# A change to a kernel

A Trainium2 kernel in Tile. Each change is traced through the code before it is run; then its result is given, and at the end why.

## The reference

~~~python
import numpy as np
import jax
import jax.numpy as jnp
def _softmax(x, axis=-1):
    return jax.nn.softmax(x, axis=axis)
def _gelu(x):
    return jax.nn.gelu(x, approximate=True)
def _silu(x):
    return jax.nn.silu(x)
def _sigmoid(x):
    return jax.nn.sigmoid(x)
def _layernorm(x, axis=-1, eps=1e-05):
    m = jnp.mean(x, axis=axis, keepdims=True)
    v = jnp.var(x, axis=axis, keepdims=True)
    return (x - m) / jnp.sqrt(v + eps)
def _scatter_add(tgt, idx, src, axis=0):
    return tgt.at[idx].add(src)
def _segment_sum(src, seg, n):
    return jax.ops.segment_sum(src, seg, n)
kernel_name = 'mk_seq_postln_d1_jaxref_r4_8a79c0'
def setup_inputs(seed: int=0):
    np.random.seed(seed)
    _w = jnp.asarray
    def _L0_attn_setup():
        import jax, jax.numpy as jnp
        import numpy as np
        from functools import partial
        B_, L_, H_, DIN_, K_, N_, R_ = (2, 512, 256, 512, 4, 16, 64)
        def _selective_scan(x, delta, A, Bm, Cm, D):
            dA = jnp.exp(jnp.einsum('bld,dn->bldn', delta, A))
            dBx = jnp.einsum('bld,bln->bldn', delta * x, Bm)
            b, l, d, n = dA.shape
            def step(z, inp):
                dA_t, dBx_t, c_t = inp
                z = dA_t * z + dBx_t
                y = jnp.einsum('bdn,bn->bd', z, c_t)
                return (z, y)
            z0 = jnp.zeros((b, d, n), x.dtype)
            _, ys = jax.lax.scan(step, z0, (jnp.moveaxis(dA, 1, 0), jnp.moveaxis(dBx, 1, 0), jnp.moveaxis(Cm, 1, 0)))
            y = jnp.moveaxis(ys, 0, 1)
            return y + x * D
        key = jax.random.key(seed)
        ks = jax.random.split(key, 9)
        s = lambda f: 1.0 / f ** 0.5
        A = jnp.tile(jnp.arange(1, N_ + 1, dtype=jnp.float32)[None, :], (DIN_, 1))
        return {'hidden_states': jax.random.normal(ks[0], (B_, L_, H_), jnp.float32), 'w_in': jax.random.normal(ks[1], (2 * DIN_, H_), jnp.float32) * s(H_), 'w_conv': jax.random.normal(ks[2], (DIN_, 1, K_), jnp.float32) * s(DIN_), 'w_xproj': jax.random.normal(ks[3], (R_ + 2 * N_, DIN_), jnp.float32) * s(DIN_), 'w_dt': jax.random.normal(ks[4], (DIN_, R_), jnp.float32) * s(R_), 'b_dt': jnp.zeros((DIN_,), jnp.float32), 'A_log': jnp.log(A), 'D': jnp.ones((DIN_,), jnp.float32), 'w_out': jax.random.normal(ks[5], (H_, DIN_), jnp.float32) * s(DIN_)}
    _L0_attn_in = _L0_attn_setup()
    def _L0_ffn_setup():
        import jax, jax.numpy as jnp
        import numpy as np
        NUM_HEADS = 16
        TOP_K = 2
        key = jax.random.key(seed)
        ks = jax.random.split(key, 5)
        B, S, D, E = (4, 512, 256, 8)
        scale = 0.02
        return {'x': jax.random.normal(ks[0], (B, S, D), dtype=jnp.float32), 'W_qkv': jax.random.normal(ks[1], (D, 3 * D), dtype=jnp.float32) * scale, 'b_qkv': jnp.zeros((3 * D,), dtype=jnp.float32), 'W_gate': jax.random.normal(ks[2], (D, E), dtype=jnp.float32) * scale, 'b_gate': jnp.zeros((E,), dtype=jnp.float32), 'W_experts': jax.random.normal(ks[3], (E, D, D), dtype=jnp.float32) * scale, 'b_experts': jnp.zeros((E, D), dtype=jnp.float32)}
    _L0_ffn_in = _L0_ffn_setup()
    _d = {'L0_attn_hidden_states': _L0_attn_in['hidden_states'], 'L0_attn_w_in': _L0_attn_in['w_in'], 'L0_attn_w_conv': _L0_attn_in['w_conv'], 'L0_attn_w_xproj': _L0_attn_in['w_xproj'], 'L0_attn_w_dt': _L0_attn_in['w_dt'], 'L0_attn_b_dt': _L0_attn_in['b_dt'], 'L0_attn_A_log': _L0_attn_in['A_log'], 'L0_attn_D': _L0_attn_in['D'], 'L0_attn_w_out': _L0_attn_in['w_out'], 'L0_ffn_W_qkv': _L0_ffn_in['W_qkv'], 'L0_ffn_b_qkv': _L0_ffn_in['b_qkv'], 'L0_ffn_W_gate': _L0_ffn_in['W_gate'], 'L0_ffn_b_gate': _L0_ffn_in['b_gate'], 'L0_ffn_W_experts': _L0_ffn_in['W_experts'], 'L0_ffn_b_experts': _L0_ffn_in['b_experts']}
    _x0 = _d['L0_attn_hidden_states']
    _d['L0_attn_hidden_states'] = jax.random.normal(jax.random.fold_in(jax.random.key(seed), 1), (8, 1024, 256), dtype=_x0.dtype)
    del _x0
    return _d
def reference(L0_attn_hidden_states, L0_attn_w_in, L0_attn_w_conv, L0_attn_w_xproj, L0_attn_w_dt, L0_attn_b_dt, L0_attn_A_log, L0_attn_D, L0_attn_w_out, L0_ffn_W_qkv, L0_ffn_b_qkv, L0_ffn_W_gate, L0_ffn_b_gate, L0_ffn_W_experts, L0_ffn_b_experts):
    def _L0_attn_ref(hidden_states, w_in, w_conv, w_xproj, w_dt, b_dt, A_log, D, w_out):
        import jax, jax.numpy as jnp
        import numpy as np
        from functools import partial
        B_, L_, H_, DIN_, K_, N_, R_ = (2, 512, 256, 512, 4, 16, 64)
        def _selective_scan(x, delta, A, Bm, Cm, D):
            dA = jnp.exp(jnp.einsum('bld,dn->bldn', delta, A))
            dBx = jnp.einsum('bld,bln->bldn', delta * x, Bm)
            b, l, d, n = dA.shape
            def step(z, inp):
                dA_t, dBx_t, c_t = inp
                z = dA_t * z + dBx_t
                y = jnp.einsum('bdn,bn->bd', z, c_t)
                return (z, y)
            z0 = jnp.zeros((b, d, n), x.dtype)
            _, ys = jax.lax.scan(step, z0, (jnp.moveaxis(dA, 1, 0), jnp.moveaxis(dBx, 1, 0), jnp.moveaxis(Cm, 1, 0)))
            y = jnp.moveaxis(ys, 0, 1)
            return y + x * D
        b, l, h = hidden_states.shape
        d_in, n = A_log.shape
        hs_res = hidden_states @ w_in.T
        hs, res = (hs_res[..., :d_in], hs_res[..., d_in:])
        xc = jnp.moveaxis(hs, 1, 2)
        xc = jax.lax.conv_general_dilated(xc, w_conv, window_strides=(1,), padding=[(K_ - 1, 0)], dimension_numbers=('NCH', 'OIH', 'NCH'), feature_group_count=d_in)
        hs = jax.nn.silu(jnp.moveaxis(xc, 1, 2))
        A = -jnp.exp(A_log)
        x_dbl = hs @ w_xproj.T
        dt, Bm, Cm = (x_dbl[..., :R_], x_dbl[..., R_:R_ + n], x_dbl[..., R_ + n:])
        delta = jax.nn.softplus(dt @ w_dt.T + b_dt)
        y = _selective_scan(hs, delta, A, Bm, Cm, D)
        y = y * jax.nn.silu(res)
        return y @ w_out.T
    def _L0_ffn_ref(x, W_qkv, b_qkv, W_gate, b_gate, W_experts, b_experts):
        import jax, jax.numpy as jnp
        import numpy as np
        NUM_HEADS = 16
        TOP_K = 2
        B, S, D = x.shape
        H = NUM_HEADS
        hd = D // H
        E = W_gate.shape[-1]
        qkv = (x @ W_qkv + b_qkv).reshape(B, S, 3, H, hd)
        q, k, v = (qkv[:, :, 0], qkv[:, :, 1], qkv[:, :, 2])
        attn = jnp.einsum('bqhd,bkhd->bhqk', q, k) / jnp.sqrt(jnp.asarray(hd, x.dtype))
        attn = jax.nn.softmax(attn, axis=-1)
        attn_out = jnp.einsum('bhqk,bkhd->bqhd', attn, v).reshape(B, S, D)
        gate = jax.nn.softmax(x @ W_gate + b_gate, axis=-1)
        top_g, top_i = jax.lax.top_k(gate, TOP_K)
        combine = jnp.sum(jax.nn.one_hot(top_i, E, dtype=x.dtype) * top_g[..., None], axis=2)
        expert_out = jnp.einsum('bsd,edf->bsef', x, W_experts) + b_experts
        moe_out = jnp.einsum('bsef,bse->bsf', expert_out, combine)
        return attn_out + moe_out
    x = L0_attn_hidden_states
    x = _layernorm(x + _L0_attn_ref(x, L0_attn_w_in, L0_attn_w_conv, L0_attn_w_xproj, L0_attn_w_dt, L0_attn_b_dt, L0_attn_A_log, L0_attn_D, L0_attn_w_out), axis=-1)
    x = _layernorm(x + _L0_ffn_ref(x, L0_ffn_W_qkv, L0_ffn_b_qkv, L0_ffn_W_gate, L0_ffn_b_gate, L0_ffn_W_experts, L0_ffn_b_experts), axis=-1)
    return x
_drawn_inputs = setup_inputs
def setup_inputs(seed=0):
    import zlib
    import numpy as np
    out = dict(_drawn_inputs(seed))
    spreads = {'L0_attn_b_dt': (0.0, 2.0),
     'L0_attn_D': (1.0, 0.6),
     'L0_ffn_b_qkv': (0.0, 0.1),
     'L0_ffn_b_gate': (0.0, 0.1),
     'L0_ffn_b_experts': (0.0, 0.329)}
    factors = {'L0_attn_w_xproj': 8.0,
     'L0_attn_w_dt': 8.0,
     'L0_attn_A_log': 28.819,
     'L0_ffn_W_qkv': 5.679}
    for name, (base, spread) in spreads.items():
        noise = np.random.default_rng([zlib.crc32(name.encode()), seed]).standard_normal(out[name].shape)
        drawn = base * np.exp(spread * noise) if base else spread * noise
        out[name] = jnp.asarray(drawn.astype(out[name].dtype))
    for name, factor in factors.items():
        out[name] = (out[name] * factor).astype(out[name].dtype)
    return out
~~~

## The kernel

This version passes the check below. Parts that the changes do not touch are left out, as marked.

~~~python
from contextlib import ExitStack
import concourse.bass as bass
import concourse.tile as tile
from concourse import mybir
from concourse._compat import with_exitstack
from concourse.masks import make_identity
F32 = mybir.dt.float32
F32R = mybir.dt.float32r
AF = mybir.ActivationFunctionType
ALU = mybir.AluOpType
AX = mybir.AxisListType
PSUM = bass.MemoryType.PSUM
DRAM = bass.MemoryType.DRAM
P = 128
H = 256
DIN = 512
NS = 16
R = 64
KC = 4
CH = DIN // P
HK = H // P
LT = 512
NH = 16
HD = 16
NE = 8
EPS = 1e-5
def step(gen):
    if gen is not None:
        next(gen, None)
def drain(gen):
    if gen is not None:
        for _ in gen:
            pass
SLOTS = """
ph1 e12 ph2 e13 ph3 e14 e15 po0
po1 po2 po3 - - pc0 pc1 -
- - - yt0 yt1 pr0 pr1 pg
- q0 q1 v0 v1 pc2 pc3 q2
- px0 px1 q3 e0 pd0 pd1 gt
- e1 bi0 e2 bi1 pd2 pd3 e3
- e4 e5 e6 - pr2 pr3 e7
- e8 e9 pt0 pt1 e10 e11 ph0
""".split()
@with_exitstack
def scan_moe_layer(
    ctx, tc, ident, x, w_in, w_conv, w_x, w_dt, b_dt, a_log, d_skip, w_out, sel, rep,
    w_gate, b_gate, w_exp, b_exp, w_qkv, b_qk, acc, qk, v,
):
    nc = tc.nc
    NB, L, _ = x.shape
    NSTEP = L // LT
    TT = LT // P
    NM, NR, ND = 4, 4, 32
    ORDER = (0, 2, 1, 3)
    wp = ctx.enter_context(tc.tile_pool(name="s_w", bufs=1))
    p1 = ctx.enter_context(tc.tile_pool(name="s_1", bufs=1))
    p2 = ctx.enter_context(tc.tile_pool(name="s_2", bufs=2))
    p4 = ctx.enter_context(tc.tile_pool(name="s_4", bufs=4))
    p5 = ctx.enter_context(tc.tile_pool(name="s_5", bufs=5))
    p6 = ctx.enter_context(tc.tile_pool(name="s_6", bufs=6))
    ps_y = ctx.enter_context(tc.tile_pool(name="s_psy", bufs=1, space=PSUM))
    ps_a = ctx.enter_context(tc.tile_pool(name="s_psa", bufs=3, space=PSUM))
    ps_b = ctx.enter_context(tc.tile_pool(name="s_psb", bufs=1, space=PSUM))
    ps_m = ctx.enter_context(tc.tile_pool(name="s_psm", bufs=3, space=PSUM))
    dp = ctx.enter_context(tc.tile_pool(name="s_dram", bufs=2, space=DRAM))
    steps = [(b, s) for b in range(NB) for s in range(NSTEP)]
    NSTEPS, QUADS = len(steps), CH * 4
    K = NSTEPS * QUADS
    work = [{} for _ in steps]
    quads = {}
    def load_x(i, tag):
        b, s = steps[i]
        pool = p1 if tag == "xp" else p2
        t = work[i][tag] = pool.tile([P, TT, H], F32, tag=tag, name=f"{tag}_{b}_{s}")
        nc.sync.dma_start(t, x[b, s * LT : (s + 1) * LT, :].rearrange("(t p) h -> p t h", p=P))
    load_x(0, "xp")
    wi = wp.tile([P, HK, 2 * DIN], F32, name="wi")
    nc.sync.dma_start(wi, w_in.rearrange("(k p) d -> p k d", p=P))
    wc = wp.tile([P, CH, NR], F32, name="wc")
    nc.sync.dma_start(wc, w_conv)
    sl = wp.tile([P, ND], F32, name="sl")
    nc.sync.dma_start(sl, sel)
    wx = wp.tile([P, CH, R + 48], F32, name="wx")
    nc.vector.memset(wx, 0.0)
    wxr = w_x.rearrange("(c p) r -> p c r", p=P)
    nc.sync.dma_start(wx[:, :, 0 : R + NS], wxr[:, :, 0 : R + NS])
    nc.sync.dma_start(wx[:, :, R + 32 : R + 48], wxr[:, :, R + NS : R + 2 * NS])
    wd = wp.tile([R, DIN], F32, name="wd")
    nc.sync.dma_start(wd, w_dt)
    bd = wp.tile([P, CH], F32, name="bd")
    nc.sync.dma_start(bd, b_dt)
    dd = wp.tile([P, CH], F32, name="dd")
    nc.sync.dma_start(dd, d_skip)
    am = wp.tile([P, CH, 4, NR], F32, name="am")
    nc.sync.dma_start(am.rearrange("p c g r -> p (c g r)"), a_log)
    wo = wp.tile([P, CH, H], F32, name="wo")
    nc.sync.dma_start(wo, w_out.rearrange("(c p) h -> p c h", p=P))
    rp = wp.tile([R + NS, 2, P], F32, name="rp")
    nc.sync.dma_start(rp[R : R + NS].rearrange("n g p -> n (g p)"), rep)
    cw = wp.tile([P, CH, NR, ND], F32, name="cw")
    for c in range(CH):
        for r in range(NR):
            nc.vector.tensor_scalar_mul(cw[:, c, r, :], sl, wc[:, c, r : r + 1])
    amf = am.rearrange("p c g r -> p (c g r)")
    nc.scalar.activation(amf, amf, AF.Exp)
    nc.vector.tensor_scalar_mul(amf, amf, -1.0)
    dg = wp.tile([P, CH, P], F32, name="dg")
    for c in range(CH):
        nc.vector.tensor_scalar_mul(dg[:, c, :], ident, dd[:, c : c + 1])
    half = wp.tile([P, TT], F32, name="half")
    nc.gpsimd.memset(half, -0.5)
    zero = wp.tile([P, KC - 1], F32, name="zero")
    nc.gpsimd.memset(zero, 0.0)
    wg = wp.tile([P, HK, NE], F32, name="wg")
    nc.sync.dma_start(wg, w_gate.rearrange("(k p) e -> p k e", p=P))
    bg = wp.tile([1, NE], F32, name="bg")
    nc.sync.dma_start(bg, b_gate.unsqueeze(0))
    one = wp.tile([1, P], F32, name="one")
    nc.gpsimd.memset(one, 1.0)
    be = rp[0:NE].rearrange("n g p -> n (g p)")
    nc.sync.dma_start(be, b_exp)
    wr = wp.tile([P, HK, 3 * H], F32, name="wr")
    nc.sync.dma_start(wr, w_qkv.rearrange("(k p) f -> p k f", p=P))
    bqk = wp.tile([P, 2, HK], F32, name="bqk")
    nc.sync.dma_start(bqk, b_qk)
    lower = wp.tile([P, NE, NE], F32, name="lower")
    nc.gpsimd.memset(lower, 1.0)
    nc.gpsimd.affine_select(
        out=lower, in_=lower, compare_op=ALU.is_gt, fill=0.0, base=0,
        pattern=[[1, NE], [-1, NE]], channel_multiplier=0,
    )
    state = wp.tile([P, CH, 4, NR], F32, name="state")
    def bank(name):
        return ps_m.tile([P, LT], F32, tag="mm", name=name)
    def transposed(name, xt, k):
        pt = bank(name)
        for t in range(TT):
            nc.tensor.transpose(pt[:, t * P : (t + 1) * P], xt[:, t, k * P : (k + 1) * P], ident)
        return pt
    def unit_pt(i, k):
        o = work[i]
        pt = transposed(f"pt_{i}_{k}", o["xp"], k)
        if k == 0:
            o["xT"] = p1.tile([P, HK, LT], F32, tag="xT", name=f"xT_{i}")
        yield 2, lambda: nc.scalar.copy(o["xT"][:, k, :], pt)
    def project(name, i, col):
        pr = bank(name)
        for k in range(HK):
            nc.tensor.matmul(pr, wi[:, k, col : col + P], work[i]["xT"][:, k, :], start=(k == 0), stop=(k == HK - 1))
        return pr
    def load_taps(i, c):
        b, s = steps[i]
        t = work[i]["hx", c] = p2.tile([P, NR, LT], F32, tag="hx", name=f"hx_{i}_{c}")
        src = work[i]["hd", c].rearrange("(r d) t -> d r t", d=ND)
        for k in range(KC):
            nc.sync.dma_start(t[ND * k : ND * k + ND], src[:, :, s * LT + k : s * LT + k + LT])
    def unit_ph(i, c):
        b, s = steps[i]
        o = work[i]
        ph = project(f"ph_{i}_{c}", i, c * P)
        hd = work[i - 1]["hd", c] if s else dp.tile([P, KC - 1 + L], F32, tag=f"hd{c}", name=f"hd_{b}_{c}")
        o["hd", c] = hd
        def read():
            hs = p4.tile([P, LT], F32, tag="st", name=f"hs_{i}_{c}")
            nc.scalar.copy(hs, ph)
            if s == 0:
                nc.sync.dma_start(hd[:, 0 : KC - 1], zero)
            nc.sync.dma_start(hd[:, KC - 1 + s * LT : KC - 1 + (s + 1) * LT], hs)
            if c < 2:
                load_taps(i, c)
        yield 2, read
    def unit_pc(i, c):
        o = work[i]
        pc = o["pc", c] = bank(f"pc_{i}_{c}")
# ... lines 175 to 179 left out
        def read():
            for d in (c - 1, c):
                o["u", d] = p6.tile([P, LT], F32, tag="u", name=f"u_{i}_{d}")
                nc.scalar.activation(o["u", d], o.pop(("pc", d)), AF.Silu)
        if c % 2:
            yield 2, read
    def unit_px(i, j):
# ... lines 187 to 189 left out
        px = o["px"]
        for c in (2 * j, 2 * j + 1):
            nc.tensor.matmul(px[: R + 48, :], wx[:, c, :], o["u", c], start=(c == 0), stop=(c == CH - 1))
        def read():
            xd = o["xd"] = p2.tile([R + 48, LT], F32, tag="xd", name=f"xd_{i}")
            nc.scalar.copy(xd, px[: R + 48, :])
            bc = o["bc"] = dp.tile([2, NS, LT], F32, tag="bc", name=f"bc_{i}")
            for a in range(2):
                nc.sync.dma_start(bc[a], xd[R + 32 * a : R + 32 * a + NS, :])
        if j:
            yield 2, read
    def unit_pd(i, c):
        o = work[i]
        pd = o["pd", c] = bank(f"pd_{i}_{c}")
        nc.tensor.matmul(pd, wd[:, c * P : (c + 1) * P], o["xd"][0:R, :], start=True, stop=True)
        def read():
            for d in (c - 1, c):
                du = p2.tile([P, 2, LT], F32, tag="du", name=f"du_{i}_{d}")
                nc.scalar.activation(du[:, 0, :], o.pop(("pd", d)), AF.Softplus, bias=bd[:, d : d + 1])
                nc.gpsimd.tensor_mul(du[:, 1, :], du[:, 0, :], o["u", d])
                dl = o["dl", d] = dp.tile([P, 2, LT], F32, tag=f"dl{d}", name=f"dl_{i}_{d}")
                nc.sync.dma_start(dl, du)
        if c % 2:
            yield 2, read
    def unit_pr(i, c):
        o = work[i]
        o["pr", c] = project(f"pr_{i}_{c}", i, DIN + c * P)
        if c == 0:
            o["g"] = p2.tile([P, CH, LT], F32, tag="g", name=f"g_{i}")
        def read():
            for d in (c - 1, c):
                nc.scalar.activation(o["g"][:, d, :], o.pop(("pr", d)), AF.Silu)
        if c % 2:
            yield 2, read
    def unit_po(i, t):
        o = work[i]
        xt = o["xf"]
        if t == 0:
            for key, shape in (("mv", [P, TT, 2]), ("rs", [P, TT]), ("nm", [P, TT])):
                o[key] = p1.tile(shape, F32, tag=f"ln_{key}", name=f"{key}_s{i}")
# ... lines 230 to 235 left out
        def read():
            nc.vector.tensor_add(xt[:, t, :], po[:, 0:H], xt[:, t, :])
            st = p2.tile([P, 6], F32, tag="ln_st", name=f"st_s{i}_{t}")
            nc.vector.bn_stats(st, xt[:, t, :])
            nc.vector.bn_aggr(mv[:, t, :], st)
        def scale():
            nc.gpsimd.tensor_scalar_add(rs, mv[:, :, 1], EPS)
            nc.gpsimd.tensor_tensor(rs, rs, half, ALU.pow)
            nc.gpsimd.tensor_mul(nm, mv[:, :, 0], rs)
            nc.gpsimd.tensor_scalar_mul(nm, nm, -1.0)
        def apply():
            for j in (t - 1, t):
                nc.scalar.activation(xt[:, j, :], xt[:, j, :], AF.Identity, bias=nm[:, j : j + 1], scale=rs[:, j : j + 1])
        yield 2, read
        if t == TT - 1:
            yield 2, scale
        if t % 2:
            yield 9 - t // 2, apply
    def unit_yt(i, k):
        b, s = steps[i]
        o = work[i]
        pt = transposed(f"yt_{i}_{k}", o["xf"], k)
        if k == 0:
            o["yT"] = p1.tile([P, HK, LT], F32, tag="yT", name=f"yT_{i}")
        def read():
            nc.scalar.copy(o["yT"][:, k, :], pt)
        yield 2, read
    def unit_q(i, n):
        b, s = steps[i]
        o = work[i]
        c, a = divmod(n, 2)
        pq = bank(f"pq_{i}_{n}")
        for k in range(HK):
            nc.tensor.matmul(
                pq, wr[:, k, a * H + c * P : a * H + (c + 1) * P], o["yT"][:, k, :], start=(k == 0), stop=(k == HK - 1)
            )
        def read():
            hi = p4.tile([P, LT], F32R, tag="st", name=f"hi_{i}_{n}")
            lo = p4.tile([P, LT], F32R, tag="st", name=f"lo_{i}_{n}")
            bias = bqk[:, a, c : c + 1]
            nc.scalar.activation(hi, pq, AF.Identity, bias=bias)
            nc.vector.scalar_tensor_tensor(lo, pq, bias, hi.bitcast(F32), ALU.add, ALU.subtract)
            for j, t in ((0, hi), (1, lo)):
                nc.sync.dma_start(qk[b][c][a, :, j, s * LT : (s + 1) * LT], t.bitcast(F32))
        yield 2, read
    def unit_v(i, t2):
        b, s = steps[i]
        o = work[i]
        pv = bank(f"pv_{i}_{t2}")
        for j in range(2):
            t = 2 * t2 + j
            for k in range(HK):
                nc.tensor.matmul(
                    pv[:, j * H : (j + 1) * H], o["yT"][:, k, t * P : (t + 1) * P], wr[:, k, 2 * H :],
                    start=(k == 0), stop=(k == HK - 1),
                )
        def read():
            t = p4.tile([P, LT], F32, tag="st", name=f"v_{i}_{t2}")
            nc.scalar.copy(t, pv)
            rows = slice(s * LT + 2 * t2 * P, s * LT + 2 * (t2 + 1) * P)
            nc.sync.dma_start(
                v[b][rows, :].rearrange("(t p) h -> p t h", p=P), t.rearrange("p (t h) -> p t h", t=2)
            )
        yield 2, read
    def unit_pg(i, _):
        o = work[i]
        pg = bank(f"pg_{i}")[:, 0 : TT * NE].rearrange("p (t e) -> p t e", e=NE)
        for t in range(TT):
            for k in range(HK):
                nc.tensor.matmul(
                    pg[:, t, :], o["yT"][:, k, t * P : (t + 1) * P], wg[:, k, :], start=(k == 0), stop=False
                )
            nc.tensor.matmul(pg[:, t, :], one, bg, start=False, stop=True)
        full = [P, TT, NE, NE]
        lg = p1.tile([P, TT, NE], F32, tag="lg", name=f"lg_{i}")
        mx = p1.tile([P, TT], F32, tag="gmx", name=f"gmx_{i}")
        ex = p1.tile([P, TT, NE], F32, tag="gex", name=f"gex_{i}")
        sm = p1.tile([P, TT, 1], F32, tag="gsm", name=f"gsm_{i}")
        pairs = p1.tile([P, 2] + full[1:], F32, tag="gp", name=f"gp_{i}")
        gt, eq = pairs[:, 0], pairs[:, 1]
        rk = p1.tile([P, TT, NE], F32, tag="grk", name=f"grk_{i}")
        cb = o["cb"] = p1.tile([P, TT, NE], F32, tag="gcb", name=f"gcb_{i}")
        def logits():
            nc.scalar.copy(lg, pg)
            nc.vector.tensor_reduce(mx, pg, AX.X, ALU.max, negate=True)
        def compare():
            for t in range(TT):
                nc.scalar.activation(ex[:, t, :], pg[:, t, :], AF.Exp, bias=mx[:, t : t + 1], accum_out=sm[:, t, :])
            other = lg.unsqueeze(2).to_broadcast(full)
            own = pg.unsqueeze(3).to_broadcast(full)
            nc.vector.tensor_tensor(gt, other, own, ALU.is_gt)
            nc.vector.tensor_tensor(eq, other, own, ALU.is_equal)
        def ties():
            nc.vector.reciprocal(sm, sm)
            nc.gpsimd.tensor_mul(eq, eq, lower.unsqueeze(1).to_broadcast(full))
            nc.gpsimd.tensor_add(gt, gt, eq)
        def rank():
            nc.vector.tensor_reduce(rk, gt, AX.X, ALU.add)
        def chosen():
            nc.gpsimd.tensor_scalar(rk, rk, 1.5, None, ALU.is_lt)
            nc.gpsimd.tensor_mul(ex, ex, sm.to_broadcast([P, TT, NE]))
            nc.gpsimd.tensor_mul(cb, rk, ex)
        yield 2, logits
# ... lines 339 to 342 left out
    def unit_gt(i, _):
        o = work[i]
        pc = bank(f"pgt_{i}")
        for t in range(TT):
            nc.tensor.matmul(pc[:NE, t * P : (t + 1) * P], o["cb"][:, t, :], ident, start=True, stop=True)
        def read():
            o["cT"] = p1.tile([NE, LT], F32, tag="gp", name=f"gcT_{i}")
            nc.scalar.copy(o["cT"], pc[:NE, :])
        yield 2, read
    def unit_bi(i, t2):
        o = work[i]
        pe = bank(f"pbi_{i}_{t2}").rearrange("p (e f) -> p e f", e=2)
        for j in range(2):
            t = 2 * t2 + j
            nc.tensor.matmul(pe[:, j, :], o["cT"][:, t * P : (t + 1) * P], be, start=True, stop=True)
        xt = o["xf"][:, 2 * t2 : 2 * t2 + 2, :]
        yield 2, lambda: nc.vector.tensor_add(xt, pe, xt)
    weights = {}
    def load_experts(e2):
        t = weights[e2] = p2.tile([P, HK, 2, H], F32, tag="we", name=f"we_{e2}")
        for k in range(HK):
            nc.sync.dma_start(
                t[:, k], w_exp[2 * e2 : 2 * e2 + 2, k * P : (k + 1) * P, :].rearrange("e p f -> p e f")
            )
    def unit_e(i, n):
        b, s = steps[i]
        o = work[i]
        e2, t = divmod(n, TT)
        xt = o["xf"]
        if t == 0:
            load_experts((e2 + 1) % (NE // 2))
        pe = bank(f"pe_{i}_{n}")
        for k in range(HK):
            nc.tensor.matmul(
                pe, o["yT"][:, k, t * P : (t + 1) * P], weights[e2][:, k].rearrange("p e f -> p (e f)"),
                start=(k == 0), stop=(k == HK - 1),
            )
        def read():
            for j in range(2):
                e = 2 * e2 + j
                nc.vector.scalar_tensor_tensor(
                    xt[:, t, :], pe[:, j * H : (j + 1) * H], o["cb"][:, t, e : e + 1], xt[:, t, :], ALU.mult, ALU.add
                )
            if n == 2 * NE - 1:
                nc.sync.dma_start(acc[b][s * LT : (s + 1) * LT, :].rearrange("(t p) h -> p t h", p=P), xt)
        yield 2, read
    ahead = {"pt": unit_pt, "ph": unit_ph, "pc": unit_pc, "px": unit_px, "pd": unit_pd, "pr": unit_pr}
    behind = {
        "po": unit_po, "yt": unit_yt, "pg": unit_pg, "gt": unit_gt, "bi": unit_bi, "e": unit_e,
        "q": unit_q, "v": unit_v,
    }
    due = {}
    def slot(t):
        i, j = divmod(t, len(SLOTS))
        if j == 8 and 0 < i + 2 < NSTEPS:
            load_x(i + 2, "xp")
        if j == 2 and 0 < i <= NSTEPS:
            load_x(i - 1, "xf")
        for read in due.pop(t, ()):
            read()
        name = SLOTS[j].rstrip("0123456789")
        n = int(SLOTS[j][len(name) :] or 0)
        reads = ()
        if name in ahead:
            m = i + 2 if name in ("pt", "ph") and j >= 56 else i + 1
            if 0 <= m < NSTEPS:
                reads = ahead[name](m, n)
        elif name in behind:
            m = i - 2 if name == "e" and j < 16 else i - 1
            if 0 <= m < NSTEPS:
                reads = behind[name](m, n)
        for later, read in reads:
            due.setdefault(t + later, []).append(read)
    def place(k):
        i, cj = divmod(k, QUADS)
        c, j = divmod(cj, 4)
        return i, c, ORDER[j], work[i]
    def copy_b(k):
        i, c, g, o = place(k)
        pb = quads["b", k] = ps_b.tile([P, LT], F32, tag="pb", name=f"pb_{k}")
        nc.tensor.matmul(pb, rp[R : R + NS, g, :], o["xd"][R : R + NS, :], start=True, stop=True)
    def load_bc(i, g):
        o = work[i]
        for a, tag in ((0, "bt"), (1, "ct")):
            if a == 1 or g > 1:
                t = o[tag, g] = p1.tile([P, LT], F32, tag=f"{tag}{g}", name=f"{tag}_{i}_{g}")
                for m in range(NM):
                    row = o["bc"][a, 4 * m + g : 4 * m + g + 1]
                    nc.sync.dma_start(t[ND * m : ND * m + ND], row.to_broadcast([ND, LT]))
    def load_chunk(i, c):
        t = work[i]["ex", c] = p2.tile([P, NR, 2, LT], F32, tag="ex", name=f"ex_{i}_{c}")
        src = work[i].pop(("dl", c)).rearrange("(r d) a t -> d r (a t)", d=ND)
        for m in range(NM):
            nc.sync.dma_start(t[ND * m : ND * m + ND].rearrange("d r a t -> d r (a t)"), src)
    def exp(n):
        k, r = divmod(n, NR)
        if k >= K:
            return
        i, c, g, o = place(k)
        da = quads[k, r] = ps_a.tile([P, LT], F32, tag="da", name=f"da_{n}")
        nc.scalar.activation(da, o["ex", c][:, r, 0, :], AF.Exp, scale=am[:, c, g, r : r + 1])
    def times_b(k):
        if k >= K:
            return
        i, c, g, o = place(k)
        t = quads[k] = p5.tile([P, NR, LT], F32, tag="dz", name=f"dz_{k}")
        full = [P, NR, LT]
        if g < 2:
            nc.vector.tensor_mul(t, o["ex", c][:, :, 1, :], quads.pop(("b", k)).unsqueeze(1).to_broadcast(full))
        else:
            nc.gpsimd.tensor_mul(t, o["ex", c][:, :, 1, :], o["bt", g].unsqueeze(1).to_broadcast(full))
    def times_c(k):
        i, c, g, o = place(k)
        t = quads[k]
        nc.gpsimd.tensor_mul(t, t, o["ct", g].unsqueeze(1).to_broadcast([P, NR, LT]))
    def sum_states(k):
        i, c, g, o = place(k)
        if g == ORDER[0]:
            y = o["y"] = ps_y.tile([P, LT], F32, tag="y", name=f"y_{i}_{c}")
            nc.tensor.matmul(y, dg[:, c, :], o.pop(("u", c)), start=True, stop=True)
        y, t = o["y"], quads.pop(k)
        for r in range(NR):
            nc.tensor.matmul(
                y[ND * r : ND * r + ND, :], sl, t[:, r, :], start=False, stop=True, skip_group_check=True
            )
    def gate(k):
        i, c, g, o = place(k)
        if g == ORDER[-1]:
            nc.vector.tensor_mul(o["g"][:, c, :], o["y"], o["g"][:, c, :])
    eng = mybir.EngineType
    with tc.manual_schedule(engines={eng.PE, eng.Activation, eng.DVE, eng.Pool}):
        for t in range(-len(SLOTS) - 8, 0):
            slot(t)
        load_chunk(0, 0)
        for g in ORDER:
            load_bc(0, g)
        load_chunk(0, 1)
        load_experts(0)
        copy_b(0)
        times_b(0)
        copy_b(2)
        times_b(1)
        exp(0)
        exp(1)
        for k in range(K + 2):
            i, cj = divmod(k, QUADS)
            if cj > 12 and i + 1 < NSTEPS:
                load_bc(i + 1, ORDER[cj - 13])
            if cj == 0 and 0 < i < NSTEPS:
                load_bc(i, ORDER[3])
            for r in range(NR):
                if k < K:
                    _, c, g, _ = place(k)
                    da, t = quads.pop((k, r)), quads[k]
                    nc.vector.tensor_tensor_scan(
                        t[:, r, :], da, t[:, r, :],
                        0.0 if steps[i][1] == 0 else state[:, c, g, r : r + 1], ALU.mult, ALU.add,
                    )
                    exp(NR * k + r + 2)
                if r == 0 and 0 <= k - 2 < K:
                    sum_states(k - 2)
                if r == 1:
                    times_b(k + 2)
                    if cj % 4 == 3 and k // 4 + 2 < CH * NSTEPS:
                        load_chunk(*divmod(k // 4 + 2, CH))
                if r == 2 and 0 <= k - 2 < K:
                    gate(k - 2)
                if r == 3:
                    if k % 2 == 0 and k + 4 < K:
                        copy_b(k + 4)
                    if k < K:
                        if steps[i][1] + 1 < NSTEP:
                            nc.scalar.copy(state[:, c, g, :], quads[k][:, :, LT - 1])
                        times_c(k)
                slot(NR * k + r)
        for t in range(NR * (K + 2), len(SLOTS) * (NSTEPS + 1) + 18):
            slot(t)
@with_exitstack
def attention_layer(ctx, tc, ident, acc_in, qk, v, b_v, out):
    nc = tc.nc
    NB = len(acc_in)
    S = acc_in[0].shape[0]
    NT = S // P
    QB = 512
    NQ = S // QB
    TQ = QB // P
    NP = NH // 2
    HC = P // HD
    KS = 4 * HD
    RING = 3
    LEAD = 24
    TILES = 2 * NT
    PIECES = 18
    VW = HD + 1
    wp = ctx.enter_context(tc.tile_pool(name="a_w", bufs=1))
    p1 = ctx.enter_context(tc.tile_pool(name="a_1", bufs=1))
    p2 = ctx.enter_context(tc.tile_pool(name="a_2", bufs=2))
    p5 = ctx.enter_context(tc.tile_pool(name="a_5", bufs=5))
    ps_s = ctx.enter_context(tc.tile_pool(name="a_pss", bufs=3, space=PSUM))
    ps_a = ctx.enter_context(tc.tile_pool(name="a_psa", bufs=1, space=PSUM))
    ps_m = ctx.enter_context(tc.tile_pool(name="a_psm", bufs=1, space=PSUM))
    bv = wp.tile([P, H], F32, name="bv")
    nc.sync.dma_start(bv, b_v.partition_broadcast(P))
    half = wp.tile([P, NT], F32, name="ahalf")
    nc.gpsimd.memset(half, -0.5)
    vaug = []
    for i in range(2):
        t = wp.tile([P, NT, NH * VW + 32 - VW], F32, name=f"vaug{i}")
# ... lines 551 to 553 left out
    for i in range(RING):
        qmx.append(wp.tile([P, S], F32R, name=f"qmx{i}"))
        kmx.append(wp.tile([P, S], F32R, name=f"kmx{i}"))
        qst.append(wp.tile([KS + 2, 2, S], F32R, name=f"qst{i}"))
        t = wp.tile([KS + 2, 2, S], F32R, name=f"kst{i}")
        nc.gpsimd.memset(t[KS : KS + 2].bitcast(F32), 1.0)
        kst.append(t)
    def load_batch(b, o):
        acc = o["acc"] = p2.tile([P, NT, H], F32, tag="acc", name=f"acc_{b}")
        nc.sync.dma_start(acc, acc_in[b].rearrange("(t p) h -> p t h", p=P))
        vs = p1.tile([P, NT, H], F32, tag="vs", name=f"vs_{b}")
        nc.sync.dma_start(vs, v[b].rearrange("(t p) h -> p t h", p=P))
        va = o["v"] = vaug[b % 2]
        for t in range(NT):
            nc.gpsimd.tensor_add(
                va[:, t, 0 : NH * VW].rearrange("p (h d) -> p h d", d=VW)[:, :, 0:HD],
                vs[:, t, :].rearrange("p (h d) -> p h d", d=HD), bv.rearrange("p (h d) -> p h d", d=HD),
            )
    pairs = [(b, p) for b in range(NB) for p in range(NP)]
    work = [{} for _ in range(NB)]
    def load_rows(i, a, h, n, t):
        b, p = pairs[i]
        c, r = divmod(2 * p, HC)
        rows = qk[b][c][a, HD * (r + h) : HD * (r + h + n)]
        for j in range(2):
            if a == 0:
                nc.sync.dma_start(t[j::2], rows.rearrange("d i s -> (d i) s"))
            else:
                for l in range(2):
                    nc.sync.dma_start(t[2 * l + j :: 4], rows[:, j, :])
    def load_max(i):
        if i < len(pairs):
            for a, t in ((0, qmx[i % RING]), (1, kmx[i % RING])):
                load_rows(i, a, 0, 2, t.bitcast(F32))
    def load_pair(i):
        if i < len(pairs):
            for a, t in ((0, qst[i % RING]), (1, kst[i % RING])):
                for hh in range(2):
                    load_rows(i, a, hh, 1, t[0:KS, hh, :].bitcast(F32))
    def maxima():
        def insert(i, mn):
            pt = ps_m.tile([P, P], F32, tag="mm", name=f"pm_{i}")
            nc.tensor.transpose(pt[:TILES, :], mn, ident)
            mr = p2.tile([TILES, 2, P], F32R, tag="mr", name=f"mr_{i}")
            nc.scalar.copy(mr[:, 0, :], pt[:TILES, :])
            nc.vector.tensor_sub(mr[:, 1, :], pt[:TILES, :], mr[:, 0, :].bitcast(F32))
            for hh in range(2):
                for l in range(2):
                    nc.sync.dma_start(
                        qst[i % RING][KS + l : KS + l + 1, hh, :].bitcast(F32),
                        mr[hh * NT : (hh + 1) * NT, l, :].bitcast(F32),
                    )
        mn = None
        for i, (b, p) in enumerate(pairs):
            qt_, kt_ = qmx[i % RING], kmx[i % RING]
            mh = p2.tile([P, 2, NT, NQ], F32, tag="mh", name=f"mh_{b}_{p}")
            for t in range(NT):
                for kh in range(NQ):
                    s = ps_s.tile([P, 2, QB], F32, tag="s", name=f"sm_{b}_{p}_{t}_{kh}")
# ... lines 613 to 622 left out
            mn = p2.tile([P, TILES], F32, tag="mn", name=f"mn_{b}_{p}")
# ... lines 624 to 629 left out
    def score(n):
        i, m = divmod(n, TILES)
        kt, hh = divmod(m, 2)
        qt_, kt_ = qst[i % RING], kst[i % RING]
        s = ps_s.tile([P, S], F32, tag="s", name=f"sc_{i}_{kt}_{hh}")
        for q in range(NQ):
            cols = slice(q * QB, (q + 1) * QB)
            nc.tensor.matmul(s[:, cols], kt_[:, hh, kt * P : (kt + 1) * P], qt_[:, hh, cols], start=True, stop=True)
        e = live[n] = p5.tile([P, S], F32, tag="es", name=f"es_{i}_{kt}_{hh}")
        nc.scalar.activation(e, s, AF.Exp, scale=HD**-0.5)
        if m == TILES - 1:
            load_pair(i + RING)
    def weigh(n):
# ... lines 643 to 646 left out
        if kt == 0:
            live["av"] = ps_a.tile([P, QB], F32, tag="av", name=f"av_{i}")
# ... lines 649 to 657 left out
        if kt == NT - 1:
            avs = live["avs"] = p2.tile([P, QB], F32, tag="avs", name=f"avs_{i}")
            nc.scalar.copy(avs, av)
    def collect(i):
        b, p = pairs[i]
        avs, acc = live.pop("avs"), work[b]["acc"]
        pt = ps_m.tile([P, TQ, NQ, 2, 32], F32, tag="mm", name=f"pa_{i}")
# ... lines 665 to 668 left out
        rc = p2.tile([P, TQ, NQ, 2, 1], F32, tag="rc", name=f"rc_{i}")
        nc.vector.reciprocal(rc, pt[:, :, :, :, HD : HD + 1])
        ot = p2.tile([P, NQ, TQ, 2, HD], F32, tag="ot", name=f"ot_{i}")
# ... lines 672 to 677 left out
    def normalize(b):
        acc = work[b]["acc"]
        mv = p2.tile([P, NT, 2], F32, tag="ln_mv", name=f"mv_a{b}")
        yield
        for t in range(NT):
            st = p2.tile([P, 6], F32, tag="ln_st", name=f"st_a{b}_{t}")
# ... lines 684 to 686 left out
        rs = p2.tile([P, NT], F32, tag="ln_rs", name=f"rs_a{b}")
# ... lines 688 to 701 left out
    ALL = TILES * len(pairs)
    PER = TILES * NP
    eng = mybir.EngineType
    with tc.manual_schedule(engines={eng.PE, eng.Activation, eng.DVE, eng.Pool}):
        mx = maxima()
# ... lines 707 to 714 left out
        for n in range(ALL + 7):
# ... lines 716 to 724 left out
            done = (n - 6) // TILES - 1
            if (n - 6) % TILES == 0 and 0 <= done < len(pairs):
                collect(done)
                if done % NP == NP - 1:
                    gens.insert(0, normalize(done // NP))
            elif gens and due >= 1.0:
                due = min(due - 1.0, 0.5)
                if next(gens[0], gens) is gens:
# ... lines 733 to 736 left out
def tile_kernel(
    ctx: ExitStack, tc, x, w_in, w_conv, w_x, w_dt, b_dt, a_log, d_skip, w_out, sel, rep,
    w_qkv, b_qk, b_v, w_gate, b_gate, w_exp, b_exp, out,
):
    nc = tc.nc
    cpool = ctx.enter_context(tc.tile_pool(name="const", bufs=1))
    dpool = ctx.enter_context(tc.tile_pool(name="x2", bufs=1, space=DRAM))
    ident = cpool.tile([P, P], F32, name="ident")
    make_identity(nc, ident)
    NB, L, _ = x.shape
    acc = [dpool.tile([L, H], F32, tag=f"acc_{b}", name=f"acc_d{b}") for b in range(NB)]
    qk = [
        [dpool.tile([2, P, 2, L], F32, tag=f"qk_{b}_{c}", name=f"qk_{b}_{c}") for c in range(HK)] for b in range(NB)
    ]
    v = [dpool.tile([L, H], F32, tag=f"v_{b}", name=f"v_d{b}") for b in range(NB)]
    scan_moe_layer(
        tc, ident, x, w_in, w_conv, w_x, w_dt, b_dt, a_log, d_skip, w_out, sel, rep,
        w_gate, b_gate, w_exp, b_exp, w_qkv, b_qk, acc, qk, v,
    )
    attention_layer(tc, ident, acc, qk, v, b_v, out)
def kernel(**inputs):
    import numpy as np
    import concourse.bacc as bacc
    from concourse.bass_utils import run_bass_kernel_spmd
    i = {k.removeprefix("L0_attn_").removeprefix("L0_ffn_"): np.asarray(v) for k, v in inputs.items()}
    b_qkv = i["b_qkv"]
    laid = {
        "x": i["hidden_states"],
        "w_in": i["w_in"].T,
        "w_conv": i["w_conv"].reshape(CH, 4, 32, KC).transpose(3, 2, 0, 1).reshape(P, CH, 4),
        "w_x": i["w_xproj"].T,
        "w_dt": i["w_dt"].T,
        "b_dt": i["b_dt"].reshape(CH, P).T,
        "a_log": i["A_log"].reshape(CH, 4, 32, 4, 4).transpose(3, 2, 0, 4, 1).reshape(P, CH * 16),
        "d_skip": i["D"].reshape(CH, P).T,
        "w_out": i["w_out"].T,
        "sel": np.tile(np.eye(32, dtype=np.float32), (4, 1)),
        "rep": np.repeat(np.eye(NS, dtype=np.float32).reshape(NS, 4, 4)[:, :, :2].transpose(0, 2, 1), 32, axis=2).reshape(NS, 2 * P),
        "w_qkv": i["W_qkv"],
        "b_qk": b_qkv[: 2 * H].reshape(2, H // P, P).transpose(2, 0, 1),
        "b_v": b_qkv[2 * H :],
        "w_gate": i["W_gate"],
# ... lines 779 to 784 left out
    for name, a in laid.items():
        a = np.ascontiguousarray(a)
        arrays[f"in_{name}"] = a
        args.append(nc.dram_tensor(f"in_{name}", a.shape, mybir.dt.from_np(a.dtype), kind="ExternalInput").ap())
    out = nc.dram_tensor("out_0", laid["x"].shape, F32, kind="ExternalOutput").ap()
# ... lines 790 to 794 left out
~~~

## The check

Each version is built for the chip and then run in the instruction-level simulator with its race detector on. The run must end, and the outputs must be finite and agree with the reference within bounds. A version can fail by a data race, a semaphore race, a deadlock, NaN or inf, wrong values, a read of memory that it has not written, or a refusal by the build. The simulator fills memory that was never written with NaN and refuses most reads of bytes that still belong to an earlier tile. Tile gives a tile its slot at its first write; tiles of one tag take their slots in the order in which the code first writes them, while other ready work may be reordered; a deadlock over slots is found when the kernel is built.

## Change 1, to the kernel above

~~~diff
--- before.py
+++ after.py
@@ -32,18 +32,18 @@
         for _ in gen:
             pass
 SLOTS = """
-ph1 e12 ph2 e13 ph3 e14 e15 po0
-po1 po2 po3 - - pc0 pc1 -
-- - - yt0 yt1 pr0 pr1 pg
-- q0 q1 v0 v1 pc2 pc3 q2
-- px0 px1 q3 e0 pd0 pd1 gt
-- e1 bi0 e2 bi1 pd2 pd3 e3
-- e4 e5 e6 - pr2 pr3 e7
-- e8 e9 pt0 pt1 e10 e11 ph0
+ph1 e10 ph2 e11 ph3 e12 - po0
+po1 po2 po3 e13 - pc0 pc1 e14
+- e15 - yt0 yt1 pr0 pr1 pg
+- q0 v0 q1 - pc2 pc3 e0
+- px0 px1 v1 q2 pd0 pd1 -
+- q3 gt e1 - pd2 pd3 e2
+- e3 bi0 e4 bi1 pr2 pr3 e5
+- e6 e7 - e8 - e9 ph0
 """.split()
 @with_exitstack
 def scan_moe_layer(
-    ctx, tc, ident, x, w_in, w_conv, w_x, w_dt, b_dt, a_log, d_skip, w_out, sel, rep,
+    ctx, tc, ident, x, x_t, w_in, w_conv, w_x, w_dt, b_dt, a_log, d_skip, w_out, sel,
     w_gate, b_gate, w_exp, b_exp, w_qkv, b_qk, acc, qk, v,
 ):
     nc = tc.nc
@@ -68,18 +68,23 @@
     K = NSTEPS * QUADS
     work = [{} for _ in steps]
     quads = {}
-    def load_x(i, tag):
+    def load_x(i):
         b, s = steps[i]
-        pool = p1 if tag == "xp" else p2
-        t = work[i][tag] = pool.tile([P, TT, H], F32, tag=tag, name=f"{tag}_{b}_{s}")
+        t = work[i]["xf"] = p2.tile([P, TT, H], F32, tag="xf", name=f"xf_{b}_{s}")
         nc.sync.dma_start(t, x[b, s * LT : (s + 1) * LT, :].rearrange("(t p) h -> p t h", p=P))
-    load_x(0, "xp")
+    def load_xt(i):
+        b, s = steps[i]
+        t = work[i]["xT"] = p1.tile([P, HK, LT], F32, tag="xT", name=f"xT_{b}_{s}")
+        nc.sync.dma_start(t, x_t[b, :, s * LT : (s + 1) * LT].rearrange("(k p) t -> p k t", p=P))
     wi = wp.tile([P, HK, 2 * DIN], F32, name="wi")
-    nc.sync.dma_start(wi, w_in.rearrange("(k p) d -> p k d", p=P))
+    wir = w_in.rearrange("(k p) d -> p k d", p=P)
+    load_xt(0)
+    nc.sync.dma_start(wi[:, :, 0:DIN], wir[:, :, 0:DIN])
     wc = wp.tile([P, CH, NR], F32, name="wc")
     nc.sync.dma_start(wc, w_conv)
     sl = wp.tile([P, ND], F32, name="sl")
     nc.sync.dma_start(sl, sel)
+    nc.sync.dma_start(wi[:, :, DIN:], wir[:, :, DIN:])
     wx = wp.tile([P, CH, R + 48], F32, name="wx")
     nc.vector.memset(wx, 0.0)
     wxr = w_x.rearrange("(c p) r -> p c r", p=P)
@@ -95,8 +100,6 @@
     nc.sync.dma_start(am.rearrange("p c g r -> p (c g r)"), a_log)
     wo = wp.tile([P, CH, H], F32, name="wo")
     nc.sync.dma_start(wo, w_out.rearrange("(c p) h -> p c h", p=P))
-    rp = wp.tile([R + NS, 2, P], F32, name="rp")
-    nc.sync.dma_start(rp[R : R + NS].rearrange("n g p -> n (g p)"), rep)
     cw = wp.tile([P, CH, NR, ND], F32, name="cw")
     for c in range(CH):
         for r in range(NR):
@@ -117,7 +120,7 @@
     nc.sync.dma_start(bg, b_gate.unsqueeze(0))
     one = wp.tile([1, P], F32, name="one")
     nc.gpsimd.memset(one, 1.0)
-    be = rp[0:NE].rearrange("n g p -> n (g p)")
+    be = wp.tile([NE, H], F32, name="be")
     nc.sync.dma_start(be, b_exp)
     wr = wp.tile([P, HK, 3 * H], F32, name="wr")
     nc.sync.dma_start(wr, w_qkv.rearrange("(k p) f -> p k f", p=P))
@@ -132,17 +135,6 @@
     state = wp.tile([P, CH, 4, NR], F32, name="state")
     def bank(name):
         return ps_m.tile([P, LT], F32, tag="mm", name=name)
-    def transposed(name, xt, k):
-        pt = bank(name)
-        for t in range(TT):
-            nc.tensor.transpose(pt[:, t * P : (t + 1) * P], xt[:, t, k * P : (k + 1) * P], ident)
-        return pt
-    def unit_pt(i, k):
-        o = work[i]
-        pt = transposed(f"pt_{i}_{k}", o["xp"], k)
-        if k == 0:
-            o["xT"] = p1.tile([P, HK, LT], F32, tag="xT", name=f"xT_{i}")
-        yield 2, lambda: nc.scalar.copy(o["xT"][:, k, :], pt)
     def project(name, i, col):
         pr = bank(name)
         for k in range(HK):
@@ -254,7 +246,9 @@
     def unit_yt(i, k):
         b, s = steps[i]
         o = work[i]
-        pt = transposed(f"yt_{i}_{k}", o["xf"], k)
+        pt = bank(f"yt_{i}_{k}")
+        for t in range(TT):
+            nc.tensor.transpose(pt[:, t * P : (t + 1) * P], o["xf"][:, t, k * P : (k + 1) * P], ident)
         if k == 0:
             o["yT"] = p1.tile([P, HK, LT], F32, tag="yT", name=f"yT_{i}")
         def read():
@@ -265,19 +259,21 @@
         o = work[i]
         c, a = divmod(n, 2)
         pq = bank(f"pq_{i}_{n}")
+        hi = p4.tile([P, LT], F32R, tag="st", name=f"hi_{i}_{n}")
+        lo = p4.tile([P, LT], F32R, tag="st", name=f"lo_{i}_{n}")
+        bias = bqk[:, a, c : c + 1]
         for k in range(HK):
             nc.tensor.matmul(
                 pq, wr[:, k, a * H + c * P : a * H + (c + 1) * P], o["yT"][:, k, :], start=(k == 0), stop=(k == HK - 1)
             )
         def read():
-            hi = p4.tile([P, LT], F32R, tag="st", name=f"hi_{i}_{n}")
-            lo = p4.tile([P, LT], F32R, tag="st", name=f"lo_{i}_{n}")
-            bias = bqk[:, a, c : c + 1]
             nc.scalar.activation(hi, pq, AF.Identity, bias=bias)
+        def rest():
             nc.vector.scalar_tensor_tensor(lo, pq, bias, hi.bitcast(F32), ALU.add, ALU.subtract)
             for j, t in ((0, hi), (1, lo)):
                 nc.sync.dma_start(qk[b][c][a, :, j, s * LT : (s + 1) * LT], t.bitcast(F32))
         yield 2, read
+        yield 3, rest
     def unit_v(i, t2):
         b, s = steps[i]
         o = work[i]
@@ -316,8 +312,8 @@
         rk = p1.tile([P, TT, NE], F32, tag="grk", name=f"grk_{i}")
         cb = o["cb"] = p1.tile([P, TT, NE], F32, tag="gcb", name=f"gcb_{i}")
         def logits():
+            nc.vector.tensor_reduce(mx, pg, AX.X, ALU.max, negate=True)
             nc.scalar.copy(lg, pg)
-            nc.vector.tensor_reduce(mx, pg, AX.X, ALU.max, negate=True)
         def compare():
             for t in range(TT):
                 nc.scalar.activation(ex[:, t, :], pg[:, t, :], AF.Exp, bias=mx[:, t : t + 1], accum_out=sm[:, t, :])
@@ -386,7 +382,7 @@
             if n == 2 * NE - 1:
                 nc.sync.dma_start(acc[b][s * LT : (s + 1) * LT, :].rearrange("(t p) h -> p t h", p=P), xt)
         yield 2, read
-    ahead = {"pt": unit_pt, "ph": unit_ph, "pc": unit_pc, "px": unit_px, "pd": unit_pd, "pr": unit_pr}
+    ahead = {"ph": unit_ph, "pc": unit_pc, "px": unit_px, "pd": unit_pd, "pr": unit_pr}
     behind = {
         "po": unit_po, "yt": unit_yt, "pg": unit_pg, "gt": unit_gt, "bi": unit_bi, "e": unit_e,
         "q": unit_q, "v": unit_v,
@@ -394,25 +390,26 @@
     due = {}
     def slot(t):
         i, j = divmod(t, len(SLOTS))
-        if j == 8 and 0 < i + 2 < NSTEPS:
-            load_x(i + 2, "xp")
+        if j == 56 and 0 < i + 2 < NSTEPS:
+            load_xt(i + 2)
         if j == 2 and 0 < i <= NSTEPS:
-            load_x(i - 1, "xf")
+            load_x(i - 1)
         for read in due.pop(t, ()):
             read()
         name = SLOTS[j].rstrip("0123456789")
         n = int(SLOTS[j][len(name) :] or 0)
         reads = ()
         if name in ahead:
-            m = i + 2 if name in ("pt", "ph") and j >= 56 else i + 1
+            m = i + 2 if j >= 56 else i + 1
             if 0 <= m < NSTEPS:
                 reads = ahead[name](m, n)
         elif name in behind:
-            m = i - 2 if name == "e" and j < 16 else i - 1
+            m = i - 2 if name == "e" and j < 24 else i - 1
             if 0 <= m < NSTEPS:
                 reads = behind[name](m, n)
         for later, read in reads:
             due.setdefault(t + later, []).append(read)
+    LOADS = ((11, 0, 0), (13, 0, 2), (13, 1, 0), (14, 0, 1), (14, 1, 1), (15, 1, 2))
     def place(k):
         i, cj = divmod(k, QUADS)
         c, j = divmod(cj, 4)
@@ -420,15 +417,14 @@
     def copy_b(k):
         i, c, g, o = place(k)
         pb = quads["b", k] = ps_b.tile([P, LT], F32, tag="pb", name=f"pb_{k}")
-        nc.tensor.matmul(pb, rp[R : R + NS, g, :], o["xd"][R : R + NS, :], start=True, stop=True)
-    def load_bc(i, g):
-        o = work[i]
-        for a, tag in ((0, "bt"), (1, "ct")):
-            if a == 1 or g > 1:
-                t = o[tag, g] = p1.tile([P, LT], F32, tag=f"{tag}{g}", name=f"{tag}_{i}_{g}")
-                for m in range(NM):
-                    row = o["bc"][a, 4 * m + g : 4 * m + g + 1]
-                    nc.sync.dma_start(t[ND * m : ND * m + ND], row.to_broadcast([ND, LT]))
+        nc.scalar.copy(pb, o["bt", g])
+    def load_bc(i, a, g):
+        o = work[i]
+        tag = ("bt", "ct")[a]
+        t = o[tag, g] = p1.tile([P, LT], F32, tag=f"{tag}{g}", name=f"{tag}_{i}_{g}")
+        for m in range(NM):
+            row = o["bc"][a, 4 * m + g : 4 * m + g + 1]
+            nc.sync.dma_start(t[ND * m : ND * m + ND], row.to_broadcast([ND, LT]))
     def load_chunk(i, c):
         t = work[i]["ex", c] = p2.tile([P, NR, 2, LT], F32, tag="ex", name=f"ex_{i}_{c}")
         src = work[i].pop(("dl", c)).rearrange("(r d) a t -> d r (a t)", d=ND)
@@ -475,21 +471,26 @@
             slot(t)
         load_chunk(0, 0)
         for g in ORDER:
-            load_bc(0, g)
+            load_bc(0, 0, g)
+        for g in ORDER:
+            load_bc(0, 1, g)
         load_chunk(0, 1)
         load_experts(0)
         copy_b(0)
         times_b(0)
+        times_b(1)
         copy_b(2)
-        times_b(1)
         exp(0)
         exp(1)
         for k in range(K + 2):
             i, cj = divmod(k, QUADS)
-            if cj > 12 and i + 1 < NSTEPS:
-                load_bc(i + 1, ORDER[cj - 13])
+            if i + 1 < NSTEPS:
+                for at, a, j in LOADS:
+                    if cj == at:
+                        load_bc(i + 1, a, ORDER[j])
             if cj == 0 and 0 < i < NSTEPS:
-                load_bc(i, ORDER[3])
+                for a in range(2):
+                    load_bc(i, a, ORDER[3])
             for r in range(NR):
                 if k < K:
                     _, c, g, _ = place(k)
@@ -508,14 +509,14 @@
                 if r == 2 and 0 <= k - 2 < K:
                     gate(k - 2)
                 if r == 3:
-                    if k % 2 == 0 and k + 4 < K:
-                        copy_b(k + 4)
+                    if k % 2 and k + 3 < K:
+                        copy_b(k + 3)
                     if k < K:
                         if steps[i][1] + 1 < NSTEP:
-                            nc.scalar.copy(state[:, c, g, :], quads[k][:, :, LT - 1])
+                            nc.gpsimd.tensor_copy(state[:, c, g, :], quads[k][:, :, LT - 1])
                         times_c(k)
                 slot(NR * k + r)
-        for t in range(NR * (K + 2), len(SLOTS) * (NSTEPS + 1) + 18):
+        for t in range(NR * (K + 2), len(SLOTS) * (NSTEPS + 1) + 20):
             slot(t)
 @with_exitstack
 def attention_layer(ctx, tc, ident, acc_in, qk, v, b_v, out):
@@ -735,7 +736,7 @@
             drain(gens.pop(0))
 @with_exitstack
 def tile_kernel(
-    ctx: ExitStack, tc, x, w_in, w_conv, w_x, w_dt, b_dt, a_log, d_skip, w_out, sel, rep,
+    ctx: ExitStack, tc, x, x_t, w_in, w_conv, w_x, w_dt, b_dt, a_log, d_skip, w_out, sel,
     w_qkv, b_qk, b_v, w_gate, b_gate, w_exp, b_exp, out,
 ):
     nc = tc.nc
@@ -750,7 +751,7 @@
     ]
     v = [dpool.tile([L, H], F32, tag=f"v_{b}", name=f"v_d{b}") for b in range(NB)]
     scan_moe_layer(
-        tc, ident, x, w_in, w_conv, w_x, w_dt, b_dt, a_log, d_skip, w_out, sel, rep,
+        tc, ident, x, x_t, w_in, w_conv, w_x, w_dt, b_dt, a_log, d_skip, w_out, sel,
         w_gate, b_gate, w_exp, b_exp, w_qkv, b_qk, acc, qk, v,
     )
     attention_layer(tc, ident, acc, qk, v, b_v, out)
@@ -762,6 +763,7 @@
     b_qkv = i["b_qkv"]
     laid = {
         "x": i["hidden_states"],
+        "x_t": i["hidden_states"].transpose(0, 2, 1),
         "w_in": i["w_in"].T,
         "w_conv": i["w_conv"].reshape(CH, 4, 32, KC).transpose(3, 2, 0, 1).reshape(P, CH, 4),
         "w_x": i["w_xproj"].T,
@@ -771,7 +773,6 @@
         "d_skip": i["D"].reshape(CH, P).T,
         "w_out": i["w_out"].T,
         "sel": np.tile(np.eye(32, dtype=np.float32), (4, 1)),
-        "rep": np.repeat(np.eye(NS, dtype=np.float32).reshape(NS, 4, 4)[:, :, :2].transpose(0, 2, 1), 32, axis=2).reshape(NS, 2 * P),
         "w_qkv": i["W_qkv"],
         "b_qk": b_qkv[: 2 * H].reshape(2, H // P, P).transpose(2, 0, 1),
         "b_v": b_qkv[2 * H :],
~~~

### Trace

1. The diff, in order.
 - `SLOTS`: still 8 rows of 8. The `pt` units are gone, and `q`, `v`, `gt`, `bi`, `e` move. `ph`, `pc`, `px`, `pd`, `pr`, `po`, `yt`, `pg` keep their places. Touches PSUM tag "mm" (3 banks), `yT`, `cb`, `we`, `xf`.
 - `load_x` serves only `xf`; `load_xt` fills `xT` by DMA from the new input `x_t`; `wi` arrives in two DMAs.
 - `rp` and `rep` go; `be` becomes its own tile.
 - `unit_pt` and `transposed` go; `unit_yt` transposes inline.
 - `unit_q`: `hi` at +2, `lo` and the DMAs at +3.
 - `logits`: the two reads of `pg` swap.
 - `slot`: `load_xt` at j 56, `e` boundary 24.
 - `copy_b`: ScalarE copies `bt` into `pb`. `load_bc` takes `a`, and bt0 and bt1 are added.
 - Preamble order, `LOADS`, `copy_b(k + 3)` at odd k, state copy on GpSimd, tail +20, host layout.

2. Banks of "mm". Does any unit ask for a bank whose reader comes later in program order? Due reads run before the unit of the same slot. Alloc/last read: e15 17/19, yt0 19/21, yt1 20/22, pr0 21/24, pr1 22/24, pg 23, q0 25/28, v0 26/28, q1 27/30, pc2 29/32, pc3 30/32, e0 31/33, px 33/36, v1 35/37, q2 36/39, pd0 and pd1 37,38/40, q3 41/44, gt 42/44, e1 43/45, pd2 and pd3 45,46/48. Third predecessors: pr0 needs e15 (19), q0 needs pr0 (24), pc2 at 29 needs q0 (28), e0 at 31 needs q1 (30), pd0 at 37 needs px (36), pd2 at 45 needs q3 (44). All are in time.

3. Rest of the ring: e3 at 49 needs pd2 (48), bi1 at 52 needs e3 (51), pr2 at 53 needs bi0 (52), e5 at 55 needs bi1 (54), e6 at 57 needs pr2 (56), ph0 at 63 needs e7 (60), ph1 at 64 needs e8 (62), po3 at 74 needs po0 (73), e13 at 75 needs po1 (74), pc0 at 77 needs po2 (75), e15 at 81 needs pc0 (80), yt0 at 83 needs pc1 (80). For `pg`, the third bank after it is asked for at slot 27 both before (v0) and now (q1), so its unprinted `compare` offset meets the same limit. No cycle.

4. Does `cb` exist when `e0` reads it? The read moves from slot 38 to 31 + 2 = 33, and `chosen` must sit at offset 10 or less from `pg` at 23. An equal slot would serve, since `pg` appends to `due` first. The yields of `compare` to `chosen` are left out, so this margin is not printed. In the other direction, the last read of the old `cb` is e15's at 19, before the new write.

5. `yT` and `xf`. Old `yT` is last read by e15 at 17, and the new one is first written at 21. `e13`, `e14`, `e15` at j 11, 15, 17 fall under `j < 24`, so m = i - 2; e0 at 31 takes i - 1. The two `xf` slots: xf(i) loads at slot 2 of i + 1, after xf(i-2) stored at slot 19 of i. The second `apply` lands at 10 + 8 = 18, before yt0 at 19. The last step's e15 read is at 64·(NSTEPS+1) + 19, inside the +20 range.

6. `we`, two slots. n = 0 at 31 loads pair 1 and needs pair 3, last used at 17. n = 4 at 51 loads pair 2 after e3 at 49. n = 8 at 60 loads pair 3 after e7 at 58. n = 12 at 69 loads pair 0 after e11 at 67. Each load follows its last reader.

7. `xT`, one slot. Readers for i + 1 end with pr3 at 54; `load_xt(i + 2)` is at 56 and ph0 at 63. The range begins at t = -72 (i = -2, j = 56), where `0 < i + 2` is false; step 0 was loaded up front, and ph0 at -65 uses it. `x_t[b]` is [256, 512] per slice, giving [128, 2, 512], matching the removed transposes.

8. "st", four slots. Could `hi` hold a slot that `lo` needs? Writes run hi0 27, lo0 28, v0 28 (q0's `rest` was appended to due[28] before v0's read), hi1 29, lo1 30. lo1 needs hi0, whose DMA follows lo0, issued earlier. No cycle. The first writes occur in `read` and `rest`, so the earlier `tile()` calls change nothing.

9. `copy_b`. ScalarE writes fp32 to PSUM, which the Trainium skill's PSUM page allows, and the DVE multiply has one PSUM input. One `pb` slot: copy 0, times 0, copy 2, then times 2 at k = 0 r = 1, copy 4 at k = 1 r = 3, times 4 at k = 2 r = 1; the last is copy 254 at k = 251, times 254 at 252. With K = 256 every even k is served. Partition 32m+d of `bt` holds state 4m+g, as `rep` produced.

10. `load_bc` against one-slot tags. bt0: last copy is of cj 12, issued at 9; reload at 11; next use at 13. bt1: last copied at 11, reload 13, use 15. bt2: last `times_b(13)` at 11, reload 14, use 15. bt3: last at 13, reload at next cj 0, use at cj 1. ct0: 12, 13, next 0. ct2: 13, 14. ct1: 14, 15. ct3: 15, next 0. `bc` of step i + 1 is written at slot 36, cj 9, before 11. All eight tiles load once per step.

11. State copy. GpSimd reads `t[:, :, 511]` into `state`, both SBUF and [128, 4], then `times_c` overwrites `t` on GpSimd. Does that depend on program order between Q7 cores? The GPSIMD page says each core serves its own 16 partitions of every instruction; both instructions touch the same partitions, so no core reads another's data. The DVE scan 16 quads later follows a dependency Tile records.

12. Small places. `logits`: DVE and ScalarE read one bank; Tile serializes same-bank pairs, and the Tensor order of `pg` is unchanged. `be`: 8 partitions from 0, same as `cT`, written before use. Space: -4 KiB `xp`, +4 KiB bt0 and bt1, `rp` and `be` 1 KiB each: net zero. `laid` places `x_t` second and drops `rep`, matching the signature.

13. Weighing: every printed hazard closes. The riskiest new access is the `bt` reload under `copy_b`, closed by `LOADS` at 11 and 13 after the copies at 9 and 11. What remains open is e0's read of `cb` at slot 33, against unprinted offsets. A pass is forecast.

Verdict before the run: it passes the check (chance of passing: 82 in 100).

### Result

The version passed the check. It also gave the right result on a Trainium2 chip.

## Why change 1 passed

A near version produced NaN or inf:

~~~text
NonfiniteError: acc_d7_72 has 131072 nan elements, 50%
~~~

From that version to this one:

~~~diff
--- before.py
+++ after.py
@@ -517,5 +517,5 @@
                         times_c(k)
                 slot(NR * k + r)
-        for t in range(NR * (K + 2), len(SLOTS) * (NSTEPS + 1) + 18):
+        for t in range(NR * (K + 2), len(SLOTS) * (NSTEPS + 1) + 20):
             slot(t)
 @with_exitstack
~~~

The easiest place to break is the end of the schedule. `e15` moves from slot 6 to slot 17, and `e13`, `e14` and `e15` belong to step i - 2, so the last step's `e15` is issued at 64·(NSTEPS + 1) + 17. Its `yield 2, read` puts the reader at +19. That reader holds the only `nc.sync.dma_start(acc[b]...` for the step, under `if n == 2 * NE - 1`. A read left in `due` runs only when `slot` is called for its time, so the loop must reach +19; `+ 20` does.

The near version's `+ 18` ends at +17. It issues the matmuls of `e15` but never pops its read. With 8 batches and 2 steps each, the last step is batch 7, rows 512 to 1023: 512 · 256 = 131072 elements, half of 1024 · 256. The message names `acc_d7_72` with exactly 131072 NaN elements, 50%, which is memory never written. In the kernel before the change `+ 18` was enough, because the last `e15` sat at slot 6 and was read at +8. The rule comes from the code: `due.pop(t, ())` has no later flush.

The other moves hold too: `LOADS` reloads bt0 and bt1 after their last copies, and each of the three "mm" banks is read before it is asked for again.

The trace in hindsight. The forecast was right. Step 5 decided it: it put the last step's `e15` read at "64·(NSTEPS+1) + 19, inside the +20 range", which is the bound that the near version misses. It closed this in one sentence, while step 13 named the `bt` reload as the riskiest access. Step 4 rested on left-out lines, the offsets between `pg` and `chosen`, and so did the `pg` bank in step 3; the pass settles both for the simulator, and the right result on a chip agrees.

To carry over. When units move in a slot table whose readers run some slots later, recompute the last unit's slot plus its delay and compare it with the end of the tail loop, above all where that reader holds the final store.
